# A change to a kernel

A Trainium2 kernel in raw Bass. Each change is traced through the code before it is run; then its result is given, and at the end why.

## The inputs

From the reference program:

~~~python
kernel_name = 'mk_decoder_preln_d1_seqx_r4_b2ba00'
~~~

The reference program's inputs, by name, type and shape:

~~~text
x: float32 [8, 256, 512]
ctx_2048: float32 [8, 256, 512]
mask_Bx1x2048_fk1: float32 [8, 1, 512]
L0_attn_Wq: float32 [2048, 512]
L0_attn_Wk: float32 [2048, 512]
L0_attn_Wv: float32 [2048, 512]
L0_attn_Wg: float32 [2048, 512]
L0_attn_Wo: float32 [512, 2048]
L0_attn_Ws1: float32 [16, 512]
L0_attn_Ws2: float32 [1024, 16]
L0_attn_bs2: float32 [1024]
L0_attn_g_norm_weight: float32 [128]
L0_xattn_Wq: float32 [256, 256]
L0_xattn_bq: float32 [256]
L0_xattn_Wk: float32 [256, 256]
L0_xattn_bk: float32 [256]
L0_xattn_Wv: float32 [256, 256]
L0_xattn_bv: float32 [256]
L0_ffn_weight1: bfloat16 [1408, 512]
L0_ffn_weight2: bfloat16 [1408, 512]
L0_ffn_weight3: bfloat16 [512, 1408]
~~~

## The kernel

This version passes the check below. Parts that the changes do not touch are left out, as marked.

~~~python
from contextlib import ExitStack
import numpy as np
import concourse.bass as bass
from concourse import mybir
F32 = mybir.dt.float32
F32R = mybir.dt.float32r
BF16 = mybir.dt.bfloat16
ALU = mybir.AluOpType
ACT = mybir.ActivationFunctionType
AX_X = mybir.AxisListType.X
B, T, D = 8, 256, 512
N_TOK = B * T
H, DK, M = 16, 128, 64
RANK = 16
P = 128
# ... lines 16 to 25 left out
FF = 1408
FT = FF // P
NFLAT = FF * D // P
# ... lines 29 to 34 left out
XH, XD = 16, 16
PARTS = 8
PART = NFLAT // PARTS
# ... lines 38 to 42 left out
QUADS = 4 * B
# ... lines 44 to 62 left out
class Scope(ExitStack):
    def __init__(self, nc, tag):
        super().__init__()
        self.nc, self.tag = nc, tag
        nc.disable_value_cache = True
    def sb(self, name, shape, dt=F32):
        return self.enter_context(self.nc.sbuf_tensor(f"{self.tag}_{name}", shape, dt))
    def banks(self, name, n=1):
        return self.enter_context(self.nc.psum_tensor(f"{self.tag}_{name}", [P, n, 512], F32))
    def sems(self, names):
        self.used = [self.enter_context(self.nc.semaphore(f"{self.tag}_{n}")) for n in names.split()]
        return self.used
# ... lines 75 to 106 left out
def self_attention(nc, half, x_in, wqk, wvg, wo, gnorm, ws1, ws2, bs2, tables, masks, ident_in, x1_out,
                   nf4_in, inv_in, deq_in, nf4_out):
    with Scope(nc, f"a{half}") as s:
        sb, banks = s.sb, s.banks
# ... lines 111 to 130 left out
        mask = sb("mask", [P, 2, 384])
        tri = sb("tri", [P, 2, P])
        ident = sb("ident", [P, P])
# ... lines 134 to 194 left out
        def _(sp):
# ... lines 196 to 215 left out
            def part(k, c, more):
# ... lines 217 to 405 left out
        def low_x(dve, i):
            dve.wait_ge(xh_done, i + 1)
            part = xh[:, :, i * P:(i + 1) * P].bitcast(F32)
# ... lines 409 to 411 left out
        def _(dve):
# ... lines 413 to 459 left out
            def ok_chain(m, pm):
# ... lines 461 to 463 left out
                nc.vector.tensor_tensor(okn[:].rearrange("p t h m -> p t (h m)"),
                                        pok[:, 0, :].rearrange("p (t m) -> p t m", t=4), enz[:, pm],
                                        ALU.mult).then_inc(ok_scaled, 1)
                dve.wait_ge(ok_scaled, m + 1)
                nc.vector.reduce_max(okmax[:], okn[:].rearrange("p t h m -> p (t h) m"), AX_X).then_inc(ok_max, 1)
            def prob_chain(m):
# ... lines 470 to 472 left out
                nc.vector.reciprocal(okinv[:], oksum[:]).then_inc(prob_inv, 1)
            def gate_product(n, p, tt):
                dve.wait_ge(g_tanh, 4 * n + tt + 1)
                nc.vector.scalar_tensor_tensor(gs[:, p, tt, :], sig[:, tt % 2, :], 1.0, pj[:, tt % 2, 256:512],
                                               ALU.add, ALU.mult).then_inc(gs_done, 1)
            def w2_evac(m, i):
                dve.wait_ge(w2_ready, 4 * m + i + 1)
                nc.vector.tensor_tensor(aw[:, i, :], paw[:, i % 2, 0:384], mask[:, 1, :], ALU.mult).then_inc(w2_masked, 1)
            def norm(m, pm):
                for b in range(2):
                    i = 2 * m + b
                    dve.wait_ge(squared, i + 1)
                    after(dve, ors_done, 2 * m)
                    nc.vector.reduce_sum(ms[:, 4 * b:4 * b + 4], sq[:, b, :].rearrange("p (a d) -> p a d", a=4),
                                         AX_X).then_inc(ms_sum, 1)
                    dve.wait_ge(ms_sum, i + 1)
                    nc.vector.tensor_scalar(ms[:, 4 * b:4 * b + 4], ms[:, 4 * b:4 * b + 4], 4.0 / DK, 4.0 * EPS,
                                            ALU.mult, ALU.add).then_inc(ms_eps, 1)
                    dve.wait_ge(gs_done, 4 * m + 2 * b + 2)
                    view = gs[:, pm, 2 * b:2 * b + 2, :]
                    nc.vector.tensor_tensor(view, po[:, b, :].rearrange("p (t n) -> p t n", t=2), view,
                                            ALU.mult).then_inc(og_mul, 1)
# ... lines 495 to 499 left out
            def add_out(m, pm, tiles=range(4)):
                for tt in tiles:
                    dve.wait_ge(y_ready, 4 * m + tt + 1)
                    a = acc[:, 4 * pm + tt, :]
                    nc.vector.tensor_tensor(a, po[:, tt % 2, :], a, ALU.add).then_inc(added, 1)
# ... lines 505 to 573 left out
        def _(pe):
            mm = nc.tensor.matmul
            pe.wait_ge(const_in, N_CONST)
            for i in range(HTILES):
                pe.wait_ge(xn_done, i + 1)
# ... lines 579 to 591 left out
            def project_s(n, g, p):
# ... lines 593 to 597 left out
                rows = slice(32 * p, 32 * p + RANK + 1)
# ... lines 599 to 757 left out
                outputs(m, pm, 1)
                out_transposes(m, pm)
                project_out(m, GROUPS - 1)
# ... lines 761 to 771 stand in the diff
        mc = sb("mc", [P, B, 4])
        xn = sb("xn", [P, 2, 512])
# ... lines 774 to 780 stand in the diff
        vb = sb("vb", [P, 2, 256])
        vx = sb("vx", [P, 3, 4, XH, XD, 2])
        E = sb("E", [P, ESLOTS, 512])
        raw = sb("raw", [P, 2, 512])
        sums, att = sb("sums", [P, 2, 512]), sb("att", [P, 2, 512])
# ... lines 786 to 788 left out
        m8, ra, rb = (full[0:B, n] for n in range(3))
        mq, mk = Q[1][0:B], K[1][0:B]
        pd, pm, pa, pp = banks("pd", 3), banks("pm", 3), banks("pa"), banks("pp")
        (const_in, rows_a, rows_b, rows_out, filled, c_in, m_in, stat, aggr, eps_done, rstd_done, xn_done,
# ... lines 793 to 805 stand in the diff
        row_in, att_in, sums_out = (row_a, row_b), (att_a, att_b), (sums_a, sums_b)
        x_in = (x_in_0, x_in_1, x_in_2, x_in_3)
        ORDERS = ((0, 0, 1), (0, 1, 0))
# ... lines 809 to 815 left out
            return 16 * 16 * (b // 3 + 1)
        block = s.enter_context(nc.Block())
        def fill_stack(dma, b, w, e, seg, hp, sem):
# ... lines 819 to 825 stand in the diff
                after(sp, x2_stored, 32 * (b - 3))
                sp.dma_start(xt[:, b % 4], x1_in[b].rearrange("t p d -> p t d")).then_inc(x_in[b % 4], 16)
                sp.dma_start(mb[:, b % 4], mask_in[b:b + 1, :].to_broadcast([P, 512])).then_inc(x_in[b % 4], 16)
            def load_c(b):
                after(sp, pp_done, 6 * b)
                sp.dma_start(cx[:], ctx_in[b]).then_inc(c_in, 16)
            sp.dma_start(m8[:], mask_all).then_inc(m_in, 16)
            load_x(0)
            sp.dma_start(wq_t[:], wq).then_inc(const_in, 16)
            load_c(0)
            sp.dma_start(ident[:], ident_in).then_inc(const_in, 16)
            for dst, src in ((mc, mask_cols), (wk_t, wk), (wv_t, wv), (bqk_t, bqk)):
                sp.dma_start(dst[:], src).then_inc(const_in, 16)
            sp.dma_start(bv_t[:], bv.to_broadcast([P, 256])).then_inc(const_in, 16)
            load_x(1)
            def put_part(b, w, part):
                n = slice(2 * w, 2 * w + 2)
                if b and not w and not part:
                    sp.wait_ge(stack_in[(b - 1) % 3], stacked(b - 1))
                if b == 1 and not w and not part:
                    sp.wait_ge(stack_late, 16 * 12)
                sp.wait_ge((hi_done, lo_done)[part], 4 * b + 2 * w + 2)
                sp.dma_start(split_dram[part, w], (hi, lo)[part][:, n].bitcast(F32)).then_inc((q_split, k_split)[w], 16)
            def mask_rows(b, e):
                r = b % 3
                after(sp, dot_ready, 64 * (b - 2))
                sp.dma_start(Q[r][64 * e + 48:64 * e + 53].bitcast(F32), rows_dram[b, 0:5, :].rearrange("r (o t) -> r o t", o=1)
                             .to_broadcast([5, XH // 2, 512])).then_inc(stack_in[r], 16)
                sp.dma_start(K[r][64 * e + 48:64 * e + 54].bitcast(F32), rows_dram[b, 5:11, :].rearrange("r (o t) -> r o t", o=1)
                             .to_broadcast([6, XH // 2, 512])).then_inc(stack_in[r], 16)
            def stack(b, w, pieces):
                for k in pieces:
                    if k == 0:
                        sp.wait_ge((q_split, k_split)[w], 32 * b + 32)
                    fill_stack(sp.dma_start, b, w, k % 2, k // 2, WHOLE, stack_in[b % 3])
            def rows(u):
# ... lines 862 to 864 left out
                sp.dma_start(max_dram[u % 2], mT[:].bitcast(F32)).then_inc(max_out, 16)
                sp.wait_ge(max_out, 16 * u + 16)
                for e in range(2):
                    sp.dma_start(Q[b % 3][64 * e + 53:64 * e + 54, 2 * g:2 * g + 2].rearrange("p h t -> p (h t)").bitcast(F32),
                                 max_dram[u % 2, 8 * e:8 * e + 8, :].rearrange("(o a) t -> o (a t)", o=1)).then_inc(row_in[u % 2], 16)
            def spread(u):
                n, k = u // 2, u % 2
# ... lines 872 to 892 stand in the diff
                sp.wait_ge(x2_done, n + 1)
                sp.dma_start(x2_out[n // 2, n % 2], xt[:, n // 2 % 4, n % 2, :]).then_inc(x2_stored, 16)
            sp.wait_ge(rows_b, 3)
            sp.dma_start(rows_dram[:, 0:5, :], mq[:, 0:5, :].bitcast(F32)).then_inc(rows_out, 16)
            sp.dma_start(rows_dram[:, 5:11, :], mk[:, 0:6, :].bitcast(F32)).then_inc(rows_out, 16)
            for w in range(2):
                for part in range(2):
                    put_part(0, w, part)
# ... lines 901 to 903 left out
            sp.wait_ge(q_split, 32)
            for seg in range(3):
                fill_stack(sp.dma_start, 0, 0, 0, seg, EARLY, stack_0)
# ... lines 907 to 916 stand in the diff
                    put_part(1, w, part)
            mask_rows(1, 0)
            mask_rows(1, 1)
# ... lines 920 to 925 stand in the diff
                    G = 4 * (t % 4) + q
# ... lines 927 to 957 stand in the diff
        def _(act):
            def high(b, j):
                act.wait_ge(pp_done, 6 * b + j + 1)
                after(act, (q_split, k_split)[j // 2], 32 * b)
                nc.scalar.activation(hi[:, j, :], full[:, j, :], ACT.Copy).then_inc(hi_done, 1)
            def exponent(n):
                act.wait_ge(dot_ready, n + 1)
                after(act, av_done, (n - ESLOTS) // 4 + 1)
                nc.scalar.activation(E[:, n % ESLOTS, :], pd[:, n % 3, :], ACT.Exp, scale=XD ** -0.5).then_inc(exp_done, 1)
            def take_weighted(u):
                act.wait_ge(av_done, 4 * u + 4)
                after(act, att_in[u % 2], 16 * (u // 2))
                after(act, sums_out[u % 2], 16 * (u // 2))
                nc.scalar.activation(raw[:, u % 2, :], pa[:, 0, :], ACT.Copy).then_inc(raw_done, 1)
# ... lines 972 to 974 left out
            for seg in range(3):
                fill_stack(act.dma_start, 0, 0, 1, seg, EARLY, stack_0)
            act.wait_ge(k_split, 32)
            for seg in range(3):
                fill_stack(act.dma_start, 0, 1, 1, seg, EARLY, stack_0)
            for w in range(2):
                for seg in range(3):
                    fill_stack(act.dma_start, 0, w, 1, seg, LATE, stack_late)
            for j in range(4):
                high(1, j)
            for t in range(QUADS):
                for q in range(4):
                    for i in range(4):
                        exponent(16 * t + 4 * q + i)
# ... lines 989 to 996 stand in the diff
            nc.gpsimd.memset(half_neg[:], -0.5).then_inc(filled, 1)
            pool.wait_ge(filled, 1)
            def low(b, j):
                pool.wait_ge(hi_done, 4 * b + j + 1)
                nc.gpsimd.tensor_tensor(lo[:, j, :], full[:, j, :],
                                        hi[:, j, :].bitcast(F32), ALU.subtract).then_inc(lo_done, 1)
            def rsqrt(b):
                pool.wait_ge(eps_done, b + 1)
                nc.gpsimd.tensor_tensor(rstd[:], vare[:], half_neg[:], ALU.pow).then_inc(rstd_done, 1)
            def values(b, j):
                pool.wait_ge(pp_done, 6 * b + j + 5)
                if j == 0:
                    after(pool, av_done, 16 * (b - 2))
                for k in range(2):
                    col = mc[:, b, 2 * j + k:2 * j + k + 1].rearrange("p (h d) -> p h d", h=1).to_broadcast([P, XH, XD])
                    last = nc.gpsimd.tensor_tensor(vx[:, b % 3, 2 * j + k, :, :, 0],
                                                   vb[:, k, :].rearrange("p (h d) -> p h d", h=XH), col, ALU.mult)
                last.then_inc(vx_done, 1)
            def divide_and_add(n):
                b, ct = n // 2, n % 2
                pool.wait_ge(inv_in, 128 * (n + 1))
                nc.gpsimd.tensor_tensor(sums[:, ct], sums[:, ct], mb[:, b % 4], ALU.mult).then_inc(scaled, 1)
                pool.wait_ge(scaled, n + 1)
                pool.wait_ge(att_in[0], 16 * (n + 1))
                pool.wait_ge(att_in[1], 16 * (n + 1))
                nc.gpsimd.tensor_tensor(att[:, ct], att[:, ct], sums[:, ct], ALU.mult).then_inc(att_done, 1)
                pool.wait_ge(att_done, n + 1)
                nc.gpsimd.tensor_tensor(xt[:, b % 4, ct, :], att[:, ct], xt[:, b % 4, ct, :], ALU.add).then_inc(x2_done, 1)
            rsqrt(0)
            nc.gpsimd.memset(mx[:], 0.0).then_inc(filled, 1)
            pool.wait_ge(const_in, N_CONST)
            for j in range(4):
                low(0, j)
            nc.gpsimd.memset(vx[:, 0], 1.0).then_inc(filled, 1)
            pool.wait_ge(filled, 3)
            values(0, 0)
            values(0, 1)
            nc.gpsimd.memset(vx[:, 1], 1.0).then_inc(filled, 1)
            nc.gpsimd.memset(vx[:, 2], 1.0).then_inc(filled, 1)
            pool.wait_ge(filled, 5)
            rsqrt(1)
            for j in range(4):
                low(1, j)
# ... lines 1040 to 1058 stand in the diff
                dve.wait_ge(x_in[b % 4], 32 * (b // 4) + 32)
                after(dve, rstd_done, b)
                for ct in range(2):
                    nc.vector.bn_stats(stats[:, ct, :], xt[:, b % 4, ct, :]).then_inc(stat, 1)
                dve.wait_ge(stat, 2 * b + 2)
                after(dve, carried, b)
                nc.vector.tensor_copy(carry[:, 0:1], stats[:, 0, 0:1]).then_inc(carried, 1)
                for ct in range(2):
                    nc.vector.bn_aggr(mv[:, ct, :], stats[:, ct, :]).then_inc(aggr, 1)
                dve.wait_ge(aggr, 2 * b + 2)
                nc.vector.tensor_scalar(vare[:], mv[:, :, 1], EPS, None, ALU.add).then_inc(eps_done, 1)
            def norm(b):
                dve.wait_ge(rstd_done, b + 1)
                after(dve, pp_ready, 6 * (b - 1) + 2)
                for ct in range(2):
                    last = nc.vector.tensor_scalar(xn[:, ct, :], xt[:, b % 4, ct, :], mv[:, ct, 0:1], rstd[:, ct:ct + 1],
                                                   ALU.subtract, ALU.mult)
                last.then_inc(xn_done, 1)
            def bank(b, j):
                return (pp, pa)[j % 2] if b < 2 else pp
            def take_projection(b, j):
                dve.wait_ge(pp_ready, 6 * b + j + 1)
                src = bank(b, j)
                if j < 4:
                    after(dve, (q_split, k_split)[j // 2], 32 * b)
                    nc.vector.scalar_tensor_tensor(full[:, j, :], src[:, 0, :], bqk_t[:, j:j + 1], mb[:, b % 4],
                                                   ALU.add, ALU.mult).then_inc(pp_done, 1)
                else:
                    after(dve, vx_done, 2 * b + j - 4)
                    nc.vector.tensor_tensor(vb[:], src[:, 0, :].rearrange("p (k n) -> p k n", k=2),
                                            bv_t[:].rearrange("p (o n) -> p o n", o=1).to_broadcast([P, 2, 256]),
                                            ALU.add).then_inc(pp_done, 1)
            def mask_products():
                dve.wait_ge(m_in, 16)
                nc.vector.tensor_scalar(ra[:], m8[:], -NEG_ROOT, NEG_ROOT, ALU.mult, ALU.add).then_inc(rows_a, 1)
                nc.vector.tensor_scalar(rb[:], m8[:], NEG_ROOT, None, ALU.mult).then_inc(rows_a, 1)
# ... lines 1095 to 1102 left out
                nc.vector.tensor_scalar(mk[:, 0:2, :], mq[:, 0:2, :].bitcast(F32), 0.0, -4.0 * NEG_ROOT, ALU.mult, ALU.add).then_inc(rows_b, 1)
# ... lines 1104 to 1106 left out
                nc.vector.tensor_scalar(mk[:, 5, :], ra[:], 0.0, 1.0, ALU.mult, ALU.add).then_inc(rows_b, 1)
# ... lines 1108 to 1114 left out
            def max_rows(u):
                k = turned_slot(u)
                dve.wait_ge(pm_ready, k + 1)
                after(dve, max_out, 16 * u)
                nc.vector.tensor_scalar(mT[:], pm[0:16, k % 3, 0:P], -1.0, None, ALU.mult).then_inc(pm_done, 1)
# ... lines 1120 to 1136 stand in the diff
                b, u = t // 4, t + LEAD
                for q in range(4):
                    if q == 0 and u <= QUADS:
                        max_rows(u - 1)
                    if u < QUADS:
                        row_max(u, q)
                    if q == 0 and t >= 3 and t % 2 == 1:
                        invert((t - 3) // 2)
                    G = 4 * (t % 4) + q
# ... lines 1146 to 1156 stand in the diff
            pe.wait_ge(const_in, N_CONST)
            def bank(b, j):
                return (pp, pa)[j % 2] if b < 2 else pp
            def project(b, j):
                if j == 0:
                    pe.wait_ge(xn_done, b + 1)
                if j == 2:
                    pe.wait_ge(c_in, 16 * b + 16)
                after(pe, pp_done, 6 * b + j - (b < 2))
                dst = bank(b, j)
                if j < 4:
                    w, src = ((wq_t, xn), (wk_t, cx))[j // 2]
                    for c in range(2):
                        last = mm(dst[:, 0, :], w[:, c, (j % 2) * P:(j % 2 + 1) * P], src[:, c, :], start=c == 0, stop=c == 1)
                else:
                    for k in range(2):
                        q = 2 * (j - 4) + k
                        for c in range(2):
                            last = mm(dst[:, 0, k * 256:(k + 1) * 256], cx[:, c, q * P:(q + 1) * P], wv_t[:, c, :],
                                      start=c == 0, stop=c == 1)
# ... lines 1177 to 1185 stand in the diff
                z = slice(64 * e, 64 * e + STACK_K - 1)
                mm(pm[:, k % 3, :], Q[b % 3][z, hp, q * P:(q + 1) * P], K[b % 3][z, hp, :], start=True, stop=True).then_inc(pm_ready, 1)
            def turn_max(u):
                k = turned_slot(u)
                pe.wait_ge(pm_done, max(k - 2, maxima_slot(u, 3, 3) + 1))
                nc.tensor.transpose(pm[:, k % 3, 0:P], mx[:, u % 2, :], ident[:]).then_inc(pm_ready, 1)
            def dot(t, q, i):
# ... lines 1193 to 1197 left out
                z = slice(64 * e, 64 * e + STACK_K)
                mm(pd[:, n % 3, :], K[b % 3][z, hp, q * P:(q + 1) * P], Q[b % 3][z, hp, :], start=True, stop=True).then_inc(dot_ready, 1)
            def weighted(t, q):
                b = t // 4
                if t % 4 == 0 and q == 0:
                    pe.wait_ge(vx_done, 2 * b + 2)
                    pe.wait_ge(filled, 5)
                if t == 0 and q == 0:
                    pe.wait_ge(pp_done, 12)
                if q == 0:
                    after(pe, raw_done, t)
                for i in range(4):
                    k = 16 * t + 4 * q + i
                    pe.wait_ge(exp_done, k + 1)
# ... lines 1212 to 1223 stand in the diff
            for t in range(QUADS):
                b, u = t // 4, t + LEAD
                for q in range(4):
                    for i in (0, 2):
                        dot(t, q, i)
                        dot(t, q, i + 1)
                        if i + q == 0 and u <= QUADS:
                            turn_max(u - 1)
                        if u < QUADS:
# ... lines 1233 to 1240 stand in the diff
    clear(nc, s.used)
def nf4_scales(nc, w_in, ones_in, flat_dram, deq_dram, inv_out):
    with Scope(nc, "n") as s:
        sb = s.sb
        w = sb("w", [P, 3, NFLAT], BF16)
        ones = sb("ones", [P, P])
        scaler, inv = sb("scaler", [P, 3, BPP]), sb("inv", [P, 3, BPP])
        part, mean = sb("part", [P, 3]), sb("mean", [P, 3], BF16)
# ... lines 1249 to 1263 left out
        def _(sp):
            for i, arrived in enumerate((w_in_0, w_in_1, w_in_2)):
                sp.dma_start(w[:, i, :].rearrange("p (c n) -> p c n", c=PARTS),
                             w_in[PARTS * i:PARTS * (i + 1)].rearrange("c p n -> p c n")).then_inc(arrived, 16)
# ... lines 1268 to 1272 left out
            sp.wait_ge(inv_done, 1)
            sp.dma_start(inv_out, inv[:].rearrange("p i b -> p (i b)")).then_inc(out_done, 16)
# ... lines 1275 to 1278 left out
        def _(pe):
            pe.wait_ge(ones_done, 16)
            pe.wait_ge(part_done, 1)
            nc.tensor.matmul(total[:], ones[:], part[:], start=True, stop=True).then_inc(summed, 1)
        @block.vector
        def _(dve):
            V = nc.vector
            for i, arrived in enumerate((w_in_0, w_in_1, w_in_2)):
                dve.wait_ge(arrived, 16)
# ... lines 1288 to 1290 left out
            V.reduce_sum(part[:], scaler[:], AX_X).then_inc(part_done, 1)
            V.reciprocal(inv[:], scaler[:]).then_inc(inv_done, 1)
# ... lines 1293 to 1301 left out
            did(V.tensor_scalar(mean[:], total[:], 1.0 / NBLK, None, ALU.mult))
# ... lines 1303 to 1305 left out
            did(V.reciprocal(qi[:], smax[:]))
            did(V.tensor_scalar(qf[:], qi[:], 128.0, None, ALU.mult))
            did(V.tensor_tensor(code[:], cen[:], each(qf), ALU.mult))
            did(V.tensor_scalar(near[:], code[:], 12582912.0, -12582912.0, ALU.add, ALU.add))
            did(V.tensor_scalar(near[:], near[:], -128.0, 127.0, ALU.max, ALU.min))
            did(V.reciprocal(qi[:], qf[:]))
# ... lines 1312 to 1324 stand in the diff
        stats, mv, carry = sb("stats", [P, 4, 6]), sb("mv", [P, 4, 2]), sb("carry", [P, 1])
        vare, rstd, half_neg = sb("vare", [P, 4]), sb("rstd", [P, 4]), sb("half_neg", [P, 4])
# ... lines 1327 to 1339 stand in the diff
            for r in range(FT):
                TILES.append((i, [(slice(r * D + c * P, r * D + (c + 1) * P)) for c in range(C)],
                              w[:, :, r * P:(r + 1) * P]))
        for r in range(FT):
            TILES.append((2, [slice(q * FF + r, q * FF + r + (P - 1) * FT + 1, FT) for q in range(4)],
                          w3[:, r, :].rearrange("p (d q) -> p q d", q=4)))
# ... lines 1346 to 1359 stand in the diff
                after(sp, stored, 64 * g)
                sp.dma_start(xr[:], x2_in[bass.ds(g, 1)].rearrange("g t p d -> p (g t) d")).then_inc(r_in, 16)
                for tt in range(4):
# ... lines 1363 to 1365 left out
            with sp.Fori(1, G - 1) as g:
                step(g, True)
            step(G - 1, False)
            sp.wait_ge(stored, 64 * G)
        @block.gpsimd
        def _(pool):
            nc.gpsimd.memset(half_neg[:], -0.5).then_inc(filled, 1)
            pool.wait_ge(filled, 1)
            def prepare(g):
                pool.wait_ge(eps_done, g + 1)
                nc.gpsimd.tensor_tensor(rstd[:], vare[:], half_neg[:], ALU.pow).then_inc(rstd_done, 1)
# ... lines 1377 to 1392 left out
        def _(act):
            for t, (i, cols, dst) in enumerate(TILES):
                if t % 2 == 0:
                    act.wait_ge(w_ready, t + 1)
                    src = pa[:, t % 2, 0:256].bitcast(BF16)
                    nc.scalar.activation(dst, src.rearrange("p (q n) -> p q n", q=4), ACT.Copy).then_inc(taken_act, 1)
            def high(g, tt):
                act.wait_ge(t_ready, 4 * g + tt + 1)
                nc.scalar.activation(xh[:, :, tt * P:(tt + 1) * P], pt[:, tt % 2, :].rearrange("p (c t) -> p c t", c=C),
                                     ACT.Copy).then_inc(xh_done, 1)
# ... lines 1403 to 1427 left out
        def _(dve):
            V = nc.vector
            def norm_stats(g):
                dve.wait_ge(x_in, 16 * g + 16)
                after(dve, rstd_done, g)
                for tt in range(4):
                    V.bn_stats(stats[:, tt, :], xt[:, tt, :]).then_inc(stat, 1)
                dve.wait_ge(stat, 4 * g + 4)
                after(dve, carried, g)
                V.tensor_copy(carry[:, 0:1], stats[:, 0, 0:1]).then_inc(carried, 1)
                for tt in range(4):
                    V.bn_aggr(mv[:, tt, :], stats[:, tt, :]).then_inc(aggr, 1)
                dve.wait_ge(aggr, 4 * g + 4)
                V.tensor_scalar(vare[:], mv[:, :, 1], EPS, None, ALU.add).then_inc(eps_done, 1)
            def normed(g, tt):
                dve.wait_ge(rstd_done, g + 1)
# ... lines 1444 to 1447 left out
                V.tensor_scalar(xn[:, tt % 2, :], xt[:, tt, :], mv[:, tt, 0:1], rstd[:, tt:tt + 1],
                                ALU.subtract, ALU.mult).then_inc(xn_done, 1)
            def low(g, tt):
                dve.wait_ge(xh_done, 4 * g + tt + 1)
                V.tensor_tensor(xl[:, :, tt * P:(tt + 1) * P], pt[:, tt % 2, :].rearrange("p (c t) -> p c t", c=C),
                                xh[:, :, tt * P:(tt + 1) * P].bitcast(F32), ALU.subtract).then_inc(xl_done, 1)
            def add(g, tt):
                dve.wait_ge(r_in, 16 * g + 16)
                dve.wait_ge(y_ready, 4 * g + tt + 1)
                V.tensor_tensor(xr[:, tt, :], po[:, tt % 2, :], xr[:, tt, :], ALU.add).then_inc(y_done, 1)
            def step(g, more):
                for f in range(FT):
# ... lines 1460 to 1470 left out
                    V.tensor_tensor(hf[:, f % 2, :], pb[:, f % 2, :], sil[:, f % 2, :], ALU.mult).then_inc(hf_done, 1)
# ... lines 1472 to 1485 left out
            for t, (i, cols, dst) in enumerate(TILES):
                if t % 2 == 1:
                    dve.wait_ge(w_ready, t + 1)
                    src = pa[:, t % 2, 0:256].bitcast(BF16)
                    V.tensor_copy(dst, src.rearrange("p (q n) -> p q n", q=4)).then_inc(taken_dve, 1)
# ... lines 1491 to 1497 left out
            with dve.Fori(1, G - 1) as g:
                step(g, True)
            step(G - 1, False)
        @block.tensor
        def _(pe):
            mm = nc.tensor.matmul
            pe.wait_ge(const_in, 32)
            def transpose_x(g, tt):
                pe.wait_ge(xn_done, 4 * g + tt + 1)
                if tt >= 2:
                    pe.wait_ge(xl_done, 4 * g + tt - 1)
                else:
                    after(pe, xl_done, 4 * g)
                for c in range(C):
# ... lines 1512 to 1518 stand in the diff
                last.then_inc(w_ready, 1)
            for tt in range(4):
                transpose_x(0, tt)
            pe.wait_ge(taken_act, (len(TILES) + 1) // 2)
            pe.wait_ge(taken_dve, len(TILES) // 2)
# ... lines 1524 to 1559 left out
def decoder(nc, a, out):
    x1 = nc.dram_tensor("x1_scratch", [B, 2, P, D], F32).ap()
    x2 = nc.dram_tensor("x2_scratch", [B, 2, P, D], F32).ap()
    parts = nc.dram_tensor("parts_scratch", [2, 2, P, 2, 512], F32).ap()
    rows = nc.dram_tensor("rows_scratch", [B, 11, 512], F32).ap()
    maxima = nc.dram_tensor("maxima_scratch", [2, 16, P], F32).ap()
    sums = nc.dram_tensor("sums_scratch", [2, 8, 512], F32).ap()
    sum_inverses = nc.dram_tensor("sum_inverses_scratch", [2, 8, 512], F32).ap()
    scalers = nc.dram_tensor("scalers_scratch", [3, NBLK], F32).ap()
    rebuilt = nc.dram_tensor("rebuilt_scratch", [3, NBLK], BF16).ap()
    inverses = nc.dram_tensor("inverses_scratch", [P, 3 * BPP], F32).ap()
    weights = nc.dram_tensor("weights_scratch", [3 * PARTS, P, PART], BF16).ap()
    nf4_scales(nc, a["w"], a["ones"], scalers, rebuilt, inverses)
    for half in range(HALVES):
# ... lines 1574 to 1583 stand in the diff
        return w.reshape(GROUPS, 2, P, C, P).transpose(0, 4, 3, 1, 2)
    def paired(w):
        return w.reshape(XH // 4, 2, 2, XD, -1).transpose(1, 2, 3, 0, 4).reshape(256, -1)
# ... lines 1587 to 1590 left out
    tables = np.stack([np.concatenate([cos, cos]), np.concatenate([-sin, sin])], axis=1).astype(np.float32)
# ... lines 1592 to 1629 left out
~~~

## The check

Each version is built for the chip and then run in the instruction-level simulator with its race detector on. The run must end, and the outputs must be finite and agree with the reference within bounds. A version can fail by a data race, a semaphore race, a deadlock, NaN or inf, wrong values, a read of memory that it has not written, or a refusal by the build. The simulator fills memory that was never written with NaN and refuses most reads of bytes that still belong to an earlier tile.

## Change 1, to the kernel above

~~~diff
--- before.py
+++ after.py
@@ -761,11 +761,11 @@
             units(pe.Fori, unit, core)
     clear(nc, s.used)
 def cross_attention(nc, x1_in, ctx_in, mask_in, mask_cols, mask_all, wq, wk, wv, bqk, bv, ident_in,
-                    split_dram, rows_dram, max_dram, sums_dram, inv_dram, x2_out):
+                    split_dram, rows_dram, max_dram, sums_dram, inv_dram, x2_out, third, bv_t, w_raw, w_flat):
     with Scope(nc, "x") as s:
         sb, banks = s.sb, s.banks
-        Q = [sb(f"Q{i}", [P, XH // 2, 512], F32R) for i in range(3)]
-        K = [sb(f"K{i}", [P, XH // 2, 512], F32R) for i in range(3)]
+        Q = [sb(f"Q{i}", [P, XH // 2, 512], F32R) for i in range(2)] + third[:1]
+        K = [sb(f"K{i}", [P, XH // 2, 512], F32R) for i in range(2)] + third[1:]
         xt = sb("xt", [P, 4, 2, 512])
         cx = sb("cx", [P, 2, 512])
         mb = sb("mb", [P, 4, 512])
@@ -774,7 +774,7 @@
         stats, mv, carry = sb("stats", [P, 2, 6]), sb("mv", [P, 2, 2]), sb("carry", [P, 1])
         vare, rstd, half_neg = sb("vare", [P, 2]), sb("rstd", [P, 2]), sb("half_neg", [P, 2])
         wq_t, wk_t, wv_t = sb("wq", [P, 2, 256]), sb("wk", [P, 2, 256]), sb("wv", [P, 2, 256])
-        bqk_t, bv_t = sb("bqk", [P, 4]), sb("bv", [P, 256])
+        bqk_t = sb("bqk", [P, 4])
         ident = sb("ident", [P, P])
         hi, lo = sb("hi", [P, 4, 512], F32R), sb("lo", [P, 4, 512], F32R)
         full = lo[:].bitcast(F32)
@@ -793,13 +793,13 @@
          x_in_0, x_in_1, x_in_2, x_in_3, pp_ready, pp_done, hi_done, lo_done, q_split, k_split,
          stack_0, stack_1, stack_2, stack_late, vx_done,
          pm_ready, pm_done, max_out, row_a, row_b, dot_ready, exp_done,
-         av_done, raw_done, att_a, att_b, sums_a, sums_b, dense_in, inv_done, inv_out, inv_in, scaled, att_done, x2_done, x2_stored,
+         av_done, raw_done, att_a, att_b, sums_a, sums_b, dense_in, inv_done, inv_out, inv_in, raw_in, scaled, att_done, x2_done, x2_stored,
          carried) = s.sems(
             "const_in rows_a rows_b rows_out filled c_in m_in stat aggr eps_done rstd_done xn_done "
             "x_in_0 x_in_1 x_in_2 x_in_3 pp_ready pp_done hi_done lo_done q_split k_split "
             "stack_0 stack_1 stack_2 stack_late vx_done "
             "pm_ready pm_done max_out row_a row_b dot_ready exp_done "
-            "av_done raw_done att_a att_b sums_a sums_b dense_in inv_done inv_out inv_in scaled att_done x2_done x2_stored "
+            "av_done raw_done att_a att_b sums_a sums_b dense_in inv_done inv_out inv_in raw_in scaled att_done x2_done x2_stored "
             "carried")
         N_CONST = 16 * 7
         stack_in = (stack_0, stack_1, stack_2)
@@ -819,7 +819,8 @@
             z = slice(64 * e + 16 * seg, 64 * e + 16 * seg + 16)
             dma((Q, K)[w][b % 3][z, hp, :].bitcast(F32),
                 split_dram[ORDERS[w][seg], w, 64 * e:64 * e + 64].rearrange("(r j) o t -> r (j o) t", j=4)[:, hp]).then_inc(sem, 16)
-        EARLY, LATE, WHOLE = slice(0, 4), slice(4, 8), slice(0, 8)
+        FILLS = [(0, (2,)), (0, (3,)), (0, (4, 5)), (1, (0, 1)), (1, (2,)), (1, (3,)), (1, (4, 5))] + 9 * [(0, ())]
+        EARLY, LATE, WHOLE = slice(0, 2), slice(2, 8), slice(0, 8)
         @block.sync
         def _(sp):
             def load_x(b):
@@ -872,21 +873,27 @@
                 sp.wait_ge(raw_done, u + 1)
                 after(sp, x2_done, n - 1)
                 sp.dma_start(att[64 * k:64 * k + 64, n % 2], raw[0:P:2, u % 2]).then_inc(att_in[k], 16)
+                if n == 2 * B - 1:
+                    sp.dma_start(sums[64 * k:64 * k + 64, n % 2], raw[1:P:2, u % 2]).then_inc(sums_out[k], 16)
+                    return
                 after(sp, dense_in, 16 * (n - 1))
                 sp.dma_start(sums_dram[n % 2, 4 * k:4 * k + 4], raw[1:P:32, u % 2]).then_inc(sums_out[k], 16)
+            def load_raw(k):
+                sp.dma_start(w_raw[:, k // PARTS, k % PARTS * PART:(k % PARTS + 1) * PART], w_flat[k]).then_inc(raw_in, 16)
             def compact(n):
                 sp.wait_ge(sums_out[0], 16 * n + 16)
                 sp.wait_ge(sums_out[1], 16 * n + 16)
                 after(sp, dense_in, 16 * n)
                 after(sp, inv_out, 16 * (n - 1))
                 sp.dma_start(dense[:, n % 2], sums_dram[n % 2].rearrange("h (k t) -> (h k) t", k=16)).then_inc(dense_in, 16)
-            def expand(n):
+            def put_inverses(n):
                 sp.wait_ge(inv_done, n + 1)
                 after(sp, inv_in, 128 * n)
                 sp.dma_start(inv_dram[n % 2].rearrange("h (k t) -> (h k) t", k=16), dense[:, n % 2]).then_inc(inv_out, 16)
+            def expand(n, part):
                 after(sp, x2_done, n - 1)
                 sp.wait_ge(inv_out, 16 * n + 16)
-                for h in range(8):
+                for h in range(4 * part, 4 * part + 4):
                     sp.dma_start(sums[16 * h:16 * h + 16, n % 2],
                                  inv_dram[n % 2, h:h + 1, :].to_broadcast([16, 512])).then_inc(inv_in, 16)
             def store(n):
@@ -907,10 +914,10 @@
             sp.wait_ge(k_split, 32)
             for seg in range(3):
                 fill_stack(sp.dma_start, 0, 1, 0, seg, EARLY, stack_0)
+            load_c(1)
             for w in range(2):
                 for seg in range(3):
                     fill_stack(sp.dma_start, 0, w, 0, seg, LATE, stack_late)
-            load_c(1)
             load_x(2)
             for w in range(2):
                 for part in range(2):
@@ -920,6 +927,7 @@
             rows(0)
             stack(1, 0, range(6))
             load_c(2)
+            stack(1, 1, range(6))
             for t in range(QUADS):
                 b = t // 4
                 for q in range(4):
@@ -927,31 +935,37 @@
                     sp.wait_ge(dot_ready, 16 * t + 4 * q + 1)
                     if q == 0 and t:
                         spread(t - 1)
+                    if q == 0 and t >= 4 and t % 2 == 0:
+                        expand((t - 4) // 2, 1)
                     if q == 1 and t + 1 < QUADS:
                         rows(t + 1)
                     if q == 2 and t >= 2 and t % 2 == 0:
                         compact(t // 2 - 1)
                     if q == 2 and t >= 3 and t % 2 == 1:
-                        expand((t - 3) // 2)
-                    if q == 2 and t >= 4 and t % 2 == 0:
+                        put_inverses((t - 3) // 2)
+                    if q == 3 and t >= 3 and t % 2 == 1:
+                        expand((t - 3) // 2, 0)
+                    if q == 3 and t >= 4 and t % 2 == 0:
                         store(t // 2 - 2)
-                    if b + 1 < B and G < 6:
-                        stack(b + 1, 1, (G,))
+                    if b and b + 1 < B:
+                        stack(b + 1, *FILLS[G])
                     if b + 2 < B:
                         if G in (6, 7):
                             mask_rows(b + 2, G - 6)
-                        if 8 <= G < 12:
-                            put_part(b + 2, (G - 8) // 2, G % 2)
+                        if 9 <= G < 13:
+                            put_part(b + 2, (G - 9) // 2, (G - 9) % 2)
                         if G == 12 and b + 3 < B:
                             load_x(b + 3)
-                        if 13 <= G:
-                            stack(b + 2, 0, (2 * (G - 13), 2 * (G - 13) + 1))
-                        if G == 14 and b + 3 < B:
+                        if G == 13 and b + 3 < B:
                             load_c(b + 3)
+                        if G >= 14:
+                            stack(b + 2, 0, (G - 14,))
+                    if t >= QUADS - 6:
+                        load_raw(4 * (t + 6 - QUADS) + q)
             spread(QUADS - 1)
-            compact(2 * B - 1)
+            expand(2 * B - 2, 1)
             store(2 * B - 2)
-            expand(2 * B - 1)
+            sp.wait_ge(raw_in, 16 * 3 * PARTS)
             store(2 * B - 1)
             sp.wait_ge(x2_stored, 32 * B)
         @block.scalar
@@ -989,8 +1003,8 @@
                     if q == 0 and t:
                         take_weighted(t - 1)
                     G = 4 * (t % 4) + q
-                    if 5 <= G < 9 and t // 4 + 2 < B:
-                        high(t // 4 + 2, G - 5)
+                    if 6 <= G < 10 and t // 4 + 2 < B:
+                        high(t // 4 + 2, G - 6)
             take_weighted(QUADS - 1)
         @block.gpsimd
         def _(pool):
@@ -1040,19 +1054,20 @@
             values(1, 0)
             values(1, 1)
             for b in range(B):
+                if b:
+                    divide_and_add(2 * b - 2)
                 if b + 2 < B:
                     rsqrt(b + 2)
-                    low(b + 2, 0)
-                    low(b + 2, 1)
+                    for j in range(4):
+                        low(b + 2, j)
+                    values(b + 2, 0)
+                    values(b + 2, 1)
                 if b:
                     divide_and_add(2 * b - 1)
-                if b + 2 < B:
-                    low(b + 2, 2)
-                    low(b + 2, 3)
-                    values(b + 2, 0)
-                    values(b + 2, 1)
-                divide_and_add(2 * b)
-            divide_and_add(2 * B - 1)
+            divide_and_add(2 * B - 2)
+            for k in range(2):
+                pool.wait_ge(att_in[k], 16 * 2 * B)
+            nc.gpsimd.tensor_tensor(att[:, 1], att[:, 1], mb[:, (B - 1) % 4], ALU.mult).then_inc(att_done, 1)
         @block.vector
         def _(dve):
             def norm_stats(b):
@@ -1120,17 +1135,32 @@
             def invert(n):
                 dve.wait_ge(dense_in, 16 * (n + 1))
                 nc.vector.reciprocal(dense[:, n % 2], dense[:, n % 2]).then_inc(inv_done, 1)
+            def invert_last():
+                n, ct = 2 * B - 1, 1
+                for k in range(2):
+                    dve.wait_ge(sums_out[k], 16 * n + 16)
+                for i in range(4):
+                    part = sums[:, ct, i * P:(i + 1) * P]
+                    nc.vector.reciprocal(part, part).then_inc(inv_done, 1)
+                dve.wait_ge(inv_done, n + 4)
+                dve.wait_ge(att_done, n + 1)
+                nc.vector.tensor_tensor(att[:, ct], att[:, ct], sums[:, ct], ALU.mult).then_inc(scaled, 1)
+                dve.wait_ge(scaled, n + 1)
+                nc.vector.tensor_tensor(xt[:, (B - 1) % 4, ct, :], att[:, ct], xt[:, (B - 1) % 4, ct, :], ALU.add).then_inc(x2_done, 1)
             mask_products()
             dve.wait_ge(const_in, N_CONST)
-            for b in range(2):
-                norm_stats(b)
-                norm(b)
-                for j in range(6):
-                    take_projection(b, j)
-            dve.wait_ge(filled, 5)
+            norm_stats(0)
+            norm(0)
+            for j in range(6):
+                take_projection(0, j)
+            norm_stats(1)
+            norm(1)
+            dve.wait_ge(filled, 2)
             for u in range(LEAD):
                 if u:
                     max_rows(u - 1)
+                    for j in range(6):
+                        take_projection(1, j)
                 for q in range(4):
                     row_max(u, q)
             for t in range(QUADS):
@@ -1146,11 +1176,11 @@
                     if b + 2 < B:
                         if G == 2:
                             norm_stats(b + 2)
-                        if G == 3:
+                        if G == 4:
                             norm(b + 2)
-                        if 4 <= G < 10:
-                            take_projection(b + 2, G - 4)
-            invert(2 * B - 1)
+                        if 5 <= G < 11:
+                            take_projection(b + 2, G - 5)
+            invert_last()
         @block.tensor
         def _(pe):
             mm = nc.tensor.matmul
@@ -1177,9 +1207,9 @@
                 last.then_inc(pp_ready, 1)
             def row_scores(u, q, i):
                 b, k, h = u // 4, maxima_slot(u, q, i), head(u, i)
-                if q == 0 and i == 0:
+                if u % 4 < 2 and q == 0 and i == 0:
                     pe.wait_ge(stack_in[b % 3], stacked(b))
-                    if u == 2:
+                    if u == 1:
                         pe.wait_ge(stack_late, 16 * 12)
                 after(pe, pm_done, k - 2)
                 e, hp = h % 2, h // 2
@@ -1212,12 +1242,13 @@
                     last = mm(pa[32 * i:32 * i + 32, 0, :], vx[:, b % 3, q, head(t, i)].rearrange("p d k -> p (d k)"),
                               E[:, k % ESLOTS, :], start=q == 0, stop=q == 3)
                 last.then_inc(av_done, 1)
-            for b in range(2):
-                for j in range(6):
-                    project(b, j)
+            for j in range(6):
+                project(0, j)
             for u in range(LEAD):
                 if u:
                     turn_max(u - 1)
+                    for j in range(6):
+                        project(1, j)
                 for q in range(4):
                     for i in range(4):
                         row_scores(u, q, i)
@@ -1233,8 +1264,8 @@
                             row_scores(u, q, i)
                             row_scores(u, q, i + 1)
                     G = 4 * (t % 4) + q
-                    if 4 <= G < 10 and b + 2 < B:
-                        project(b + 2, G - 4)
+                    if 5 <= G < 11 and b + 2 < B:
+                        project(b + 2, G - 5)
                     if t + q:
                         weighted(t if q else t - 1, (q - 1) % 4)
             weighted(QUADS - 1, 3)
@@ -1312,13 +1343,12 @@
             did(V.tensor_tensor(quo[:], near[:], each(qi), ALU.mult))
             did(V.tensor_tensor(deq[:], quo[:], means, ALU.add))
     clear(nc, s.used)
-def feed_forward(nc, x2_in, w_flat, ident_in, identb_in, out):
+def feed_forward(nc, x2_in, raw, ident_in, identb_in, out):
     G = N_TOK // 512
     with Scope(nc, "f") as s:
         sb, banks = s.sb, s.banks
         w1, w2 = sb("w1", [P, C, FF], F32R), sb("w2", [P, C, FF], F32R)
         w3 = sb("w3", [P, FT, D], F32R)
-        raw = sb("raw", [P, 3, NFLAT], BF16)
         identb, ident = sb("identb", [P, P], BF16), sb("ident", [P, P])
         xt, xr, xn = sb("xt", [P, 4, D]), sb("xr", [P, 4, D]), sb("xn", [P, 2, D])
         xh, xl = sb("xh", [P, C, 512], F32R), sb("xl", [P, C, 512], F32R)
@@ -1327,13 +1357,13 @@
         sil, hf = sb("sil", [P, 2, 512]), sb("hf", [P, 2, 512])
         hh, hl = sb("hh", [P, FT, 512], F32R), sb("hl", [P, FT, 512], F32R)
         pa, pb, po, pt = banks("pa", 2), banks("pb", 2), banks("po", 2), banks("pt", 2)
-        (const_in, raw_0, raw_1, raw_2, w_ready, taken_act, taken_dve, filled, x_in, r_in, stat, aggr, eps_done, rstd_done, xn_done,
+        (const_in, w_ready, taken_act, taken_dve, filled, x_in, r_in, stat, aggr, eps_done, rstd_done, xn_done,
          t_ready, xh_done, xl_done, a_ready, b_ready, sil_done, hf_done, hh_done, hl_done,
          y_ready, y_done, stored, carried) = s.sems(
-            "const_in raw_0 raw_1 raw_2 w_ready taken_act taken_dve filled x_in r_in stat aggr eps_done rstd_done xn_done "
+            "const_in w_ready taken_act taken_dve filled x_in r_in stat aggr eps_done rstd_done xn_done "
             "t_ready xh_done xl_done a_ready b_ready sil_done hf_done hh_done hl_done "
             "y_ready y_done stored carried")
-        raw_in, taken = (raw_0, raw_1, raw_2), (taken_act, taken_dve)
+        taken = (taken_act, taken_dve)
         block = s.enter_context(nc.Block())
         TILES = []
         for i, w in enumerate((w1, w2)):
@@ -1346,14 +1376,11 @@
         @block.sync
         def _(sp):
             sp.dma_start(identb[:], identb_in).then_inc(const_in, 16)
-            sp.dma_start(ident[:], ident_in).then_inc(const_in, 16)
             def load_x(g):
                 after(sp, xn_done, 4 * g)
                 sp.dma_start(xt[:], x2_in[bass.ds(g, 1)].rearrange("g t p d -> p (g t) d")).then_inc(x_in, 16)
             load_x(0)
-            for i, arrived in enumerate(raw_in):
-                sp.dma_start(raw[:, i, :].rearrange("p (c n) -> p c n", c=PARTS),
-                             w_flat[PARTS * i:PARTS * (i + 1)].rearrange("c p n -> p c n")).then_inc(arrived, 16)
+            sp.dma_start(ident[:], ident_in).then_inc(const_in, 16)
             def step(g, more):
                 if more:
                     load_x(g + 1)
@@ -1512,7 +1539,6 @@
                     last = nc.tensor.transpose(pt[:, tt % 2, c * P:(c + 1) * P], xn[:, tt % 2, c * P:(c + 1) * P], ident[:])
                 last.then_inc(t_ready, 1)
             for t, (i, cols, dst) in enumerate(TILES):
-                pe.wait_ge(raw_in[i], 16)
                 after(pe, taken[t % 2], t // 2)
                 for q, col in enumerate(cols):
                     last = nc.tensor.transpose(pa[:, t % 2, q * 64:(q + 1) * 64].bitcast(BF16), raw[:, i, col], identb[:])
@@ -1574,10 +1600,15 @@
         self_attention(nc, half, a["x"], a["wqk"], a["wvg"], a["wo"], a["gnorm"], a["ws1"], a["ws2"], a["bs2"],
                        a["tables"], a["masks"], a["ident"],
                        x1.rearrange("(h b) t p d -> h p (b t) d", h=HALVES), a["w"], inverses, rebuilt, weights)
-    cross_attention(nc, x1, a["ctx"], a["mask"], a["maskc"], a["mask"], a["wq"], a["wk"], a["wv"], a["bqk"], a["bv"],
-                    a["ident"], parts, rows, maxima, sums, sum_inverses, x2)
-    feed_forward(nc, x2.rearrange("(g b) t p d -> g (b t) p d", b=2), weights, a["ident"], a["identb"],
-                 out.rearrange("(g b) (t p) d -> g (b t) p d", b=2, p=P))
+    with Scope(nc, "w") as kept:
+        with Scope(nc, "x") as passing:
+            third = [passing.sb(n, [P, XH // 2, 512], F32R) for n in ("Q2", "K2")]
+            bv_t = passing.sb("bv", [P, 256])
+        w_raw = kept.sb("raw", [P, 3, NFLAT], BF16)
+        cross_attention(nc, x1, a["ctx"], a["mask"], a["maskc"], a["mask"], a["wq"], a["wk"], a["wv"], a["bqk"], a["bv"],
+                        a["ident"], parts, rows, maxima, sums, sum_inverses, x2, third, bv_t, w_raw, weights)
+        feed_forward(nc, x2.rearrange("(g b) t p d -> g (b t) p d", b=2), w_raw, a["ident"], a["identb"],
+                     out.rearrange("(g b) (t p) d -> g (b t) p d", b=2, p=P))
 def lay_out(i):
     c = np.ascontiguousarray
     def heads(w):
~~~

### Trace

1. Hunks in order.
- `cross_attention` takes `third, bv_t, w_raw, w_flat`; `Q[2]`, `K[2]` and `bv_t` come from outside.
- New semaphore `raw_in`; `FILLS`; `EARLY` becomes 0:2 and `LATE` 2:8.
- SP: the last two `spread` calls also write `sums`; new `load_raw`; `expand` is split; fills and loads are rescheduled.
- ACT: `high` one step later. Pool: order changed, last divide moved.
- DVE: `invert_last`; batch 1 projections move between u=0 and u=1. PE matches.
- `feed_forward` loses its raw loads; `decoder` overlays `w_raw` on a closed scope.

2. Overlay size. NFLAT = 1408·512/128 = 5632, so `w_raw` has 3·5632·2 = 33792 bytes per partition. `Q2` and `K2` are 8·512·4 = 16384 each and `bv` 1024: 33792 in all. Is anything else covered? The inner scope closes before `w_raw` is entered, and the x tensors come after it, so the overlay is exact. The space total is unchanged. Names `x_Q2`, `x_K2`, `x_bv` and `w_raw` do not repeat.

3. Can a raw load overwrite live stacks? Slot 2 serves b=2 and b=5; b=5 ends at t=23. The first `load_raw(0)` is at t=26, after `sp.wait_ge(dot_ready, 16 * t + 4 * q + 1)`. Matmuls complete in order on TensorE, as the Trainium skill's TensorE page states, so dots and row scores of b=5 have ended. `bv` lies under the last 1024 bytes, chunk 23, at t=31 q=3. Its last reader is `take_projection(7, 5)`; its `pp_done` 48 feeds `values(7, 1)`, `vx_done` 16, `weighted(28, 0)`, and `spread(28)` waits for the resulting `raw_done`. Ordered.

4. Coverage: k = 4(t−26)+q runs 0 to 23, each [128, 704]. SP waits `raw_in` ≥ 384 = 16·24 before its last store, the full total. `feed_forward` runs as a later scope, so its removed `raw_in` waits have this replacement.

5. Is LEAD 2? Its line is left out. The new `if u:` block projects batch 1 once per u≥1. The printed fills settle it: w=1 pieces for b+1 go out until G=6, each after SP has seen that G's dot, and `row_scores(4(b+1), 0, 0)` waits for all of them. With LEAD 3 or more that score comes at G≤4 and even the version before, filling through G=5, would stop. LEAD 1 would omit `project(1, j)`, yet the former wait `if u == 2` and rows(t+1) fed at t fit a lead of 2. With 2 the block runs once, and the score falls at G=8.

6. Stack counts. For b≥2: pieces 0 and 1 of w=0 at G=14, 15 two batches before; `FILLS` gives 2, 3, (4,5), then w=1 (0,1), 2, 3, (4,5): 12 pieces, plus 4 mask DMAs, 16·16 = 256 per use. Batch 1 gets range(6) twice before the loop and `if b and` skips it afterwards. Batch 7 gets its first two at b=5 and the rest at b=6. The overwritten slot is guarded by `mask_rows`' `dot_ready` 64·(b−2), earlier on SP.

7. EARLY of two head pairs: u=0 uses four heads (four per quad over 16), hp 0 and 1; u=1 needs LATE and now waits `stack_late` 192 = 12·16. The mapping line `head` is left out, but the former pair (4 pairs, u=2) scales the same way.

8. Startup. DVE: project 0, `norm(1)`, `filled` 2 (the `mx` memset is the second increment), row_max(0), max_rows(0), takes of batch 1. PE: scores(0), turn_max(0), `project(1, j)`. `project(1, 2)` needs `c_in` 32, issued by `load_c(1)` after `pp_done` 6 and before the LATE fills. `take_projection(1, 5)` needs `vx_done` 3 from `values(1, 0)`, behind `low(1, 3)`, behind ACT's `high(1, 3)`; besides `pp_done` up to 10, from DVE's earlier takes, ACT waits only earlier `q_split`/`k_split`. SP's `put_part(1, ...)` needs those, and `rows(0)` follows; DVE wants `max_out` only in max_rows(1) at t=0. No cycle. `weighted(0, 0)` still waits `pp_done` 12 before taking `pa`.

9. Middle batch b. Norm at G=4 needs `rsqrt(b+2)`, which follows `divide_and_add(2b-2)`. That needs `expand(2b-2, 1)` at t=4b q=0: SP waits there on `raw_done` for t−1, produced after PE's `weighted(t-1, 3)` in that same G=0. Fine. Projections j at G=5+j, `high` at 6+j; `put_part` at 9 to 12 maps (0,0),(0,1),(1,0),(1,1).

10. Does SP lock at G=11 in `store(2b-1)`, ahead of `put_part(b+2, 1, 0)`? The store needs pool's `divide_and_add(2b-1)`, behind `values(b+2, 1)`, needing `pp_done` from G=10. Those takes wait `q_split`/`k_split` 32(b+2), which are batch b+1's puts. `low` needs only `hi_done`, ACT's G=9. The inverse halves went out at G=7 and G=8. It proceeds.

11. Buffer reuse: `values(b+2)` before the second divide still waits `av_done` 16b. `load_x(b+3)` at G=12 waits `x2_stored` 32b, exactly the 2b stores issued by G=11. `load_c(b+3)` at G=13 waits `pp_done` 6(b+3), reached at G=10. `expand(n, 0)` waits `x2_done` n−1, freeing `sums[n%2]`; `put_inverses(n+1)` waits `inv_in` 128(n+1), so the next batch of increments cannot meet an earlier wait.

12. The tail. `spread(30)` waits `x2_done` 14, so `divide_and_add(13)` has left `sums[:, 1]` and `att[:, 1]`. `raw[1:P:2]` holds each head's sum repeated over 16 rows, the layout `sums` needs. `sums_out` reaches 256 on each, which `invert_last` awaits. `inv_done` is 15 after `invert(14)`, then 19 = n+4. `compact(14)` at t=30 is the last; `expand(14, 0)` at t=31 q=3 and part 1 after `spread(31)` give `inv_in` 1920.

13. Mixed incrementers: `scaled` and `x2_done` each get 15 from pool and one from DVE. Could DVE's increment stand in for pool's fifteenth? DVE waits `att_done` 16, set by pool's last instruction. The Trainium skill's TensorE page calls GPSIMD strict FIFO per Q7, and the GPSIMD page completes an instruction when all eight cores have, so every earlier pool increment precedes. Arithmetic: att·mask·(1/sum) + x, same value as before. All operands are SBUF at partition 0.

14. `feed_forward`: PE still waits `const_in` 32, both identities, before any transpose; `raw` now is `w_raw` with the same shape and dtype.

15. Weighing. No fault follows from the printed lines. The riskiest access is the raw DMA into the bytes of `Q2`/`K2`, used through handles of a closed scope; the `dot_ready` wait at t≥26 closes it. How the builder regards such handles is not shown. The forecast is a pass.

Verdict before the run: it passes the check (chance of passing: 86 in 100).

### Result

The version passed the check. It also gave the right result on a Trainium2 chip.

## Why change 1 passed

A near version was refused by the build:

~~~text
AssertionError: ran out of SBUF while allocating tensor x_mx (dt.float32[128, 2, 128]); need 1024B, have 736B (base=228608, top=229344)
  line 1659, in kernel: decoder(nc, aps, out)
  line 1609, in decoder: cross_attention(nc, x1, a["ctx"], a["mask"], a["maskc"], a["mask"], a["wq"], a["wk"], a["wv"], a["bqk"], a["bv"],
  line 791, in cross_attention: mx = sb("mx", [P, 2, P])
  line 69, in sb: return self.enter_context(self.nc.sbuf_tensor(f"{self.tag}_{name}", shape, dt))
~~~

From that version to this one:

~~~diff
--- before.py
+++ after.py
@@ -762,13 +762,9 @@
     clear(nc, s.used)
 def cross_attention(nc, x1_in, ctx_in, mask_in, mask_cols, mask_all, wq, wk, wv, bqk, bv, ident_in,
-                    split_dram, rows_dram, max_dram, sums_dram, inv_dram, x2_out, w_raw, w_flat):
+                    split_dram, rows_dram, max_dram, sums_dram, inv_dram, x2_out, third, bv_t, w_raw, w_flat):
     with Scope(nc, "x") as s:
         sb, banks = s.sb, s.banks
-        spare = w_raw[:].rearrange("p i n -> p (i n)")
-        n_stack = XH // 2 * 512 * 2
-        Q = [sb(f"Q{i}", [P, XH // 2, 512], F32R) for i in range(2)]
-        K = [sb(f"K{i}", [P, XH // 2, 512], F32R) for i in range(2)]
-        for k, stacks in enumerate((Q, K)):
-            stacks.append(spare[:, k * n_stack:(k + 1) * n_stack].bitcast(F32R).rearrange("p (h t) -> p h t", h=XH // 2))
+        Q = [sb(f"Q{i}", [P, XH // 2, 512], F32R) for i in range(2)] + third[:1]
+        K = [sb(f"K{i}", [P, XH // 2, 512], F32R) for i in range(2)] + third[1:]
         xt = sb("xt", [P, 4, 2, 512])
         cx = sb("cx", [P, 2, 512])
@@ -779,5 +775,5 @@
         vare, rstd, half_neg = sb("vare", [P, 2]), sb("rstd", [P, 2]), sb("half_neg", [P, 2])
         wq_t, wk_t, wv_t = sb("wq", [P, 2, 256]), sb("wk", [P, 2, 256]), sb("wv", [P, 2, 256])
-        bqk_t, bv_t = sb("bqk", [P, 4]), sb("bv", [P, 256])
+        bqk_t = sb("bqk", [P, 4])
         ident = sb("ident", [P, P])
         hi, lo = sb("hi", [P, 4, 512], F32R), sb("lo", [P, 4, 512], F32R)
@@ -1606,7 +1602,10 @@
                        x1.rearrange("(h b) t p d -> h p (b t) d", h=HALVES), a["w"], inverses, rebuilt, weights)
     with Scope(nc, "w") as kept:
+        with Scope(nc, "x") as passing:
+            third = [passing.sb(n, [P, XH // 2, 512], F32R) for n in ("Q2", "K2")]
+            bv_t = passing.sb("bv", [P, 256])
         w_raw = kept.sb("raw", [P, 3, NFLAT], BF16)
         cross_attention(nc, x1, a["ctx"], a["mask"], a["maskc"], a["mask"], a["wq"], a["wk"], a["wv"], a["bqk"], a["bv"],
-                        a["ident"], parts, rows, maxima, sums, sum_inverses, x2, w_raw, weights)
+                        a["ident"], parts, rows, maxima, sums, sum_inverses, x2, third, bv_t, w_raw, weights)
         feed_forward(nc, x2.rearrange("(g b) t p d -> g (b t) p d", b=2), w_raw, a["ident"], a["identb"],
                      out.rearrange("(g b) (t p) d -> g (b t) p d", b=2, p=P))
~~~

The tightest place is SBUF space. `w_raw` must stay allocated from `cross_attention` into `feed_forward`, at 3·5632·2 = 33792 bytes per partition.

The near version laid `Q[2]` and `K[2]` as views over `w_raw`, using 2·16384 = 32768 bytes. It left the last 1024 bytes idle and still allocated `bv` (1024 bytes) in the x scope. Its message says `x_mx` "need 1024B, have 736B": 288 bytes short.

This version puts `bv_t` into those idle bytes with `bv_t = passing.sb("bv", [P, 256])`. 32768 + 1024 = 33792 is exactly what `w_raw` then takes. The x scope loses 1024 bytes, so 1760 are free at `mx` and 736 after it. The overall total equals that of the kernel before the change, where Q2, K2 and bv were ordinary x tensors. The rule, that live tensors must fit, comes from the message.

The overlay adds a hazard: raw chunks land on bytes still named `Q2`, `K2` and `bv`. `if t >= QUADS - 6:` starts them at t = 26, behind `sp.wait_ge(dot_ready, 16 * t + 4 * q + 1)`; batch 5, the last user of slot 2, ends at t = 23. Chunk 23, over `bv`, goes at t = 31, after the last projection is consumed.

The trace in hindsight. Step 2 decided it: 16384 + 16384 + 1024 = 33792 matches `w_raw`, so the total does not grow, which is what the near version got wrong. Step 3 closes the overwrite.



Step 5 inferred LEAD from the printed fills, and step 7 assumed the left-out `head` mapping. The pass fits both but prints neither. The doubt in step 15 over handles of a closed scope is settled: the build accepted them and the run was clean, on the chip too. Step 2 formed no absolute sum; its relative count sufficed.

To carry over. When a buffer is kept alive across two phases and earlier tensors are laid under it, count how many bytes of it they fill and whether the total still matches the passing kernel; then find the wait that puts the first overwrite after each overlaid tensor's last reader.
